# A change to a kernel

A Trainium2 kernel in raw Bass. Each change is traced through the code before it is run; then its result is given, and at the end why.

## The inputs

The reference program's inputs, by name, type and shape:

~~~text
L0_attn_x: float32 [4, 512, 128]
L0_attn_W_in: float32 [128, 512]
L0_attn_conv_w: float32 [256, 1, 4]
L0_attn_conv_b: float32 [256]
L0_attn_W_x: float32 [256, 32]
L0_attn_W_dt: float32 [256, 256]
L0_attn_b_dt: float32 [256]
L0_attn_A_log: float32 [16]
L0_attn_D: float32 [256]
L0_attn_W_out: float32 [256, 128]
L0_ffn_w_fc: float32 [512, 128]
L0_ffn_b_fc: float32 [512]
L0_ffn_w_proj: float32 [128, 512]
L0_ffn_b_proj: float32 [128]
~~~

## The kernel

This version passes the check below.

~~~python
import concourse.bass as bass
from concourse import mybir
from contextlib import ExitStack
def mamba_gated_ffn_kernel(
    nc: bass.Bass,
    x: bass.AP,
    W_in: bass.AP,
    conv_w: bass.AP,
    conv_b: bass.AP,
    W_x: bass.AP,
    W_dt: bass.AP,
    b_dt: bass.AP,
    A_log: bass.AP,
    D: bass.AP,
    W_out: bass.AP,
    w_fc: bass.AP,
    b_fc: bass.AP,
    w_proj: bass.AP,
    b_proj: bass.AP,
    out: bass.AP,
):
    f32 = mybir.dt.float32
    i32 = mybir.dt.int32
    bf16 = mybir.dt.bfloat16
    ALU = mybir.AluOpType
    ACT = mybir.ActivationFunctionType
    AXX = mybir.AxisListType.X
    P = 128
    B, S, DM = x.shape
    DI = W_dt.shape[0]
    NH = DI // P
    NS = A_log.shape[0]
    TAPS = conv_w.shape[2]
    PAD = TAPS - 1
    HID = w_fc.shape[0]
    KC = HID // P
    TB = S // P
    NB = B * TB
    QB = 32
    M_BITS = 3
    MAGIC = 1.5 * 2.0 ** (23 - M_BITS)
    EXP_MASK = 0x7F800000
    SIGN_OFF = 0x7FFFFFFF
    TINY = 2.0 ** -126
    EPS = 1e-5
    SPLIT = 3
    R = 2 * NS
    x_v = x.rearrange("b (k p) m -> b p k m", p=P)
    out_v = out.rearrange("b (k p) m -> b p k m", p=P)
    ctx = ExitStack()
    with ctx:
        def sb(name, shape, dt=f32):
            return ctx.enter_context(nc.sbuf_tensor(name, shape, dt))
        def sem(name):
            return ctx.enter_context(nc.semaphore(name))
        win = sb("win", [P, 2 * DI])
        wk = sb("wk", [P, TAPS, DI])
        taps = sb("taps", [P, NH, TAPS])
        cb = sb("cb", [P, NH])
        wx3 = sb("wx3", [P, NH, SPLIT, R])
        wdt = sb("wdt", [P, NH, DI])
        bdt = sb("bdt", [P, NH])
        alog = sb("alog", [P, NS])
        aexp = sb("aexp", [P, NS])
        aneg = sb("aneg", [P, NS])
        dskip = sb("dskip", [P, NH])
        diagd = sb("diagd", [P, NH, P])
        wout = sb("wout", [P, NH, DM])
        wfc = sb("wfc", [P, KC, DM])
        wpj = sb("wpj", [P, HID])
        wam = sb("wam", [P, 2 * HID // QB])
        wmg = sb("wmg", [P, 2 * HID // QB])
        wq = sb("wq", [P, 2, HID], bf16)
        wqT = sb("wqT", [P, 2, HID], bf16)
        bias = sb("bias", [SPLIT, HID + DM])
        bhi = sb("bhi", [SPLIT, 2, HID + DM], bf16)
        bres = sb("bres", [SPLIT, 2, HID + DM])
        later = sb("later", [SPLIT, 2])
        bsp = sb("bsp", [SPLIT, HID + DM], bf16)
        ones3 = sb("ones3", [SPLIT, P], bf16)
        ident = sb("ident", [P, P])
        identb = sb("identb", [P, P], bf16)
        sel = sb("sel", [SPLIT * R, R, P], bf16)
        xt = sb("xt", [P, NB, DM])
        xn = sb("xn", [P, NB, DM])
        stat = sb("stat", [P, NB, 6])
        mv = sb("mv", [P, NB, 2])
        std = sb("std", [P, NB])
        rstd = sb("rstd", [P, NB])
        eps = sb("eps", [P, 2])
        xam = sb("xam", [P, NB * DM // QB])
        xmg = sb("xmg", [P, NB * DM // QB])
        xqs = sb("xqs", [P, 2, NB, DM], bf16)
        xq, xqT = xqs[:, 0, :, :], xqs[:, 1, :, :]
        xnT = sb("xnT", [P, B * (PAD + S)])
        xnTb = xnT[:, :].rearrange("p (b s) -> p b s", b=B)
        xc = sb("xc", [P, NH, B, S])
        sz = sb("sz", [P, NH, B, S])
        dts = sb("dts", [P, NH, B, S])
        spv = sb("spv", [P, NH, B, S])
        dtu = spv
        bct = sb("bct", [2 * R, S])
        parts = sb("parts", [SPLIT * R, B, S], bf16)
        hf = sb("hf", [P, 2, TB, HID])
        ham = sb("ham", [P, 2, TB * HID // QB])
        hmg = sb("hmg", [P, 2, TB * HID // QB])
        hq = sb("hq", [P, 2, TB, HID], bf16)
        hqT = sb("hqT", [P, TB, KC, P], bf16)
        g = xn
        cw = hq[:, 0, :, :].rearrange("p a c -> p (a c)").bitcast(f32)
        wtmp = hqT[:, :, :, :].rearrange("p a c t -> p (a c t)").bitcast(f32)
        RB, RH, RC = 4, 2, 4
        bsb = sb("bsb", [P, RB, S])
        dbu = sb("dbu", [P, RB, NH * S])
        hb = xnT[:, 0:RH * NH * S].rearrange("p (r s) -> p r s", r=RH)
        hc = hf[:, :, :, :].rearrange("p a t m -> p (a t m)").rearrange("p (r s) -> p r s", r=RC)
        xin = dbu[:, :, :].rearrange("p r s -> p (r s)")[:, 0:(B - 1) * NH * (PAD + S)].rearrange(
            "p (b h s) -> p b h s", b=B - 1, h=NH)
        yg = sb("yg", [P, NH, S])
        ps = ctx.enter_context(nc.psum_tensor("ps", [P, 8, S], f32))
        ld_x = [sem(f"ld_x{b}") for b in range(B)]
        ld_in = sem("ld_in")
        ld_w = sem("ld_w")
        s_id = sem("s_id")
        s_ident = sem("s_ident")
        s_sel = sem("s_sel")
        s_wk = sem("s_wk")
        s_wm = sem("s_wm")
        s_hm = sem("s_hm")
        s_dtu = sem("s_dtu")
        s_dbu = sem("s_dbu")
        s_v = sem("s_v")
        s_var = sem("s_var")
        s_xn = sem("s_xn")
        s_xmg = sem("s_xmg")
        s_xq = sem("s_xq")
        s_wmg = sem("s_wmg")
        s_wq = sem("s_wq")
        s_bsp = sem("s_bsp")
        s_aneg = sem("s_aneg")
        s_diag = sem("s_diag")
        s_pad = sem("s_pad")
        s_conv = sem("s_conv")
        s_parts = sem("s_parts")
        s_abs = sem("s_abs")
        s_dt = sem("s_dt")
        s_hmg = sem("s_hmg")
        s_hq = sem("s_hq")
        s_scan = sem("s_scan")
        s_hc = sem("s_hc")
        s_yfree = sem("s_yfree")
        s_og = sem("s_og")
        s_res = sem("s_res")
        s_std = sem("s_std")
        s_tev = sem("s_tev")
        s_u = sem("s_u")
        s_mev = sem("s_mev")
        s_vev = sem("s_vev")
        s_hi = sem("s_hi")
        s_gev = sem("s_gev")
        s_g = sem("s_g")
        s_aexp = sem("s_aexp")
        s_spe = sem("s_spe")
        s_ln = sem("s_ln")
        s_bsb = sem("s_bsb")
        s_da = sem("s_da")
        s_tps = sem("s_tps")
        s_mps = sem("s_mps")
        s_vps = sem("s_vps")
        s_bcps = sem("s_bcps")
        s_gps = sem("s_gps")
        s_bps = sem("s_bps")
        s_cps = sem("s_cps")
        s_sum = sem("s_sum")
        s_ops = sem("s_ops")
        s_out = sem("s_out")
        T_BANK, M_BANK, BC_BANK, V_BANK, G_BANK = (0, 1), (2, 3, 4), (5, 1, 5, 4), (6, 7), 0
        DA_BANK, BB_BANK, CB_BANK, Y_BANK, O_BANK = 0, 3, (4, 5), 6, 2
        CREDIT_SCAN, CREDIT_B, CREDIT_SUM = NH * RB, RB, NH * RC
        CREDIT_DA = CREDIT_SCAN - NH + 1
        LEAD, LEAD_COPY = 4, 2
        GATE_AT, PROJ_AT, FINAL_AT = 1, 3, 9
        SKIP_AT = 9
        SILU_AT, STEPS_AT = 15, 13
        BACK_AT = 0
        BACK_LAG = 4
        T_W, T_XQ = B, B + 2
        M_STEPS = ["in0", "in1", "in2", "in3", "fc0", "fc1", "fc2", "fc3"]
        V_STEPS = ["dt0", "dt1", "dt2", "hq0", "dt3", "hq1", "hq2", "hq3"]
        BACK = 2
        BACK_STEPS = [(b, j) for b in range(BACK, B) for j in range(NH + 1)]
        M_SLOTS, V_SLOTS = 2 * NH, NH
        assert M_SLOTS == TB and V_SLOTS == TB * KC // 8
        def in_part(b, i):
            return (i + NH) % M_SLOTS if b == 0 else i
        def m_slot(step, j):
            return M_SLOTS * M_STEPS.index(step) + j
        def v_slot(step, j):
            return V_SLOTS * V_STEPS.index(step) + j
        def conv_done(b, k, j):
            return ((b - 1) * TAPS + k) * NH + j + 1
        def back_step(n):
            k, off = divmod(n - BACK_AT, 2)
            return BACK_STEPS[k] if off == 0 and 0 <= k < len(BACK_STEPS) else None
        def tbank(i):
            return ps[:, T_BANK[i % 2], :]
        def mbank(i):
            return ps[:, M_BANK[i % 3], :]
        def vbank(i):
            return ps[:, V_BANK[i % 2], :]
        def flat(ap):
            return ap.rearrange("p a c -> p (a c)")
        def blocks(ap):
            return ap.rearrange("p (a c) -> p a c", c=QB)
        def spread(ap):
            return ap.unsqueeze(2).broadcast_to([ap.shape[0], ap.shape[1], QB])
        block = ctx.enter_context(nc.Block())
        IN_LOADS = [
            (win[:, :], W_in),
            (cw, conv_w.rearrange("d o k -> o (d k)").broadcast_to([P, DI * TAPS])),
            (cb[:, :], conv_b.rearrange("(h p) -> p h", p=P)),
            (taps[:, :, :], conv_w.rearrange("(h p) o k -> p h (o k)", p=P)),
        ]
        W_LOADS = [
            (wfc[:, :, :], w_fc.rearrange("(c p) k -> p c k", p=P)),
            (wpj[:, :], w_proj),
            (bias[:, 0:HID], b_fc.unsqueeze(0).broadcast_to([SPLIT, HID])),
            (bias[:, HID:HID + DM], b_proj.unsqueeze(0).broadcast_to([SPLIT, DM])),
            (wdt[:, :, :], W_dt.rearrange("(h p) n -> p h n", p=P)),
            (bdt[:, :], b_dt.rearrange("(h p) -> p h", p=P)),
            (alog[:, :], A_log.unsqueeze(0).broadcast_to([P, NS])),
            (dskip[:, :], D.rearrange("(h p) -> p h", p=P)),
            (wout[:, :, :], W_out.rearrange("(h p) n -> p h n", p=P)),
        ] + [(wx3[:, :, k, :], W_x.rearrange("(h p) n -> p h n", p=P)) for k in range(SPLIT)]
        IN_LOADED, LOADED = 16 * len(IN_LOADS), 16 * len(W_LOADS)
        @block.sync
        def _(sp):
            with nc.allow_non_contiguous_dma(reason="per-channel vectors, one element per partition"):
                sp.dma_start(xt[:, 0:TB, :], x_v[0]).then_inc(ld_x[0], 16)
                for dst, src in IN_LOADS:
                    sp.dma_start(dst, src).then_inc(ld_in, 16)
                for b in range(1, B):
                    sp.dma_start(xt[:, b * TB:(b + 1) * TB, :], x_v[b]).then_inc(ld_x[b], 16)
                for dst, src in W_LOADS:
                    sp.dma_start(dst, src).then_inc(ld_w, 16)
            for b in range(B):
                sp.wait_ge(s_res, b + 1)
                sp.dma_start(out_v[b], xt[:, b * TB:(b + 1) * TB, :]).then_inc(s_out, 16)
            sp.wait_ge(s_out, 16 * B)
        @block.gpsimd
        def _(pool):
            pool.memset(ident[:, :], 0.0).then_inc(s_id, 1)
            pool.memset(ones3[:, :], 1.0).then_inc(s_id, 1)
            pool.wait_ge(s_id, 1)
            pool.affine_select(out=ident[:, :], in_=ident[:, :], compare_op=ALU.not_equal, fill=1.0, base=0,
                               pattern=[[-1, P]], channel_multiplier=1).then_inc(s_ident, 1)
            pool.wait_ge(s_ident, 1)
            pool.tensor_copy(identb[:, :], ident[:, :]).then_inc(s_ident, 1)
            pool.wait_ge(ld_in, IN_LOADED)
            pool.tensor_tensor(wk[:, :, :], win[:, 0:DI].unsqueeze(1).broadcast_to([P, TAPS, DI]),
                               cw.rearrange("p (d k) -> p k d", k=TAPS), ALU.mult).then_inc(s_wk, 1)
            pool.wait_ge(s_wmg, 1)
            pool.tensor_tensor(blocks(wtmp[:, 0:HID]), blocks(flat(wfc[:, :, :])), spread(wmg[:, 0:HID // QB]),
                               ALU.add).then_inc(s_wm, 1)
            pool.tensor_tensor(blocks(wtmp[:, HID:2 * HID]), blocks(wpj[:, :]), spread(wmg[:, HID // QB:]),
                               ALU.add).then_inc(s_wm, 1)
            pool.memset(sel[:, :, :], 0.0).then_inc(s_id, 1)
            pool.wait_ge(s_id, 3)
            for k in range(SPLIT):
                pool.affine_select(out=sel[:, :, :], in_=sel[:, :, :], compare_op=ALU.not_equal, fill=1.0,
                                   base=-R * k, pattern=[[-1, R], [0, P]], channel_multiplier=1).then_inc(s_sel, 1)
                pool.wait_ge(s_sel, k + 1)
            for b in range(B):
                pool.wait_ge(s_hmg, b + 1)
                pool.tensor_tensor(blocks(flat(hf[:, b % 2, :, :])), blocks(flat(hf[:, b % 2, :, :])), spread(hmg[:, b % 2, :]),
                                   ALU.add).then_inc(s_hm, 1)
                if b == 0:
                    pool.wait_ge(s_wk, 1)
                if b >= 2:
                    pool.wait_ge(s_vps, v_slot(f"hq{b - 2}", V_SLOTS - 1) + 1)
                pool.wait_ge(s_hm, b + 1)
                pool.tensor_tensor(blocks(flat(hq[:, b % 2, :, :])), blocks(flat(hf[:, b % 2, :, :])),
                                   spread(hmg[:, b % 2, :]), ALU.subtract).then_inc(s_hq, 1)
            def dbu_unit(b, n, unit, ready):
                pool.wait_ge(s_dtu, ready)
                pool.wait_ge(s_bsb, unit)
                pool.tensor_tensor(dbu[:, n % RB, :].rearrange("p (h s) -> p h s", h=NH), dtu[:, :, b, :],
                                   bsb[:, n % RB, :].unsqueeze(1).broadcast_to([P, NH, S]),
                                   ALU.mult).then_inc(s_dbu, 1)
            for n in range(NS):
                dbu_unit(0, n, n + 1, 1)
            with pool.Fori(1, B) as b:
                for n in range(NS):
                    dbu_unit(b, n, pool.snap(pool.to_reg(b * NS + (n + 1))), B)
        @block.scalar
        def _(act):
            act.wait_ge(s_pad, 2)
            act.activation(eps[:, 1:2], eps[:, 0:1], ACT.Sqrt).then_inc(s_std, 1)
            def deviation(b):
                act.wait_ge(s_var, b + 1)
                act.activation(std[:, b * TB:(b + 1) * TB], mv[:, b * TB:(b + 1) * TB, 1], ACT.Sqrt,
                               bias=eps[:, 0:1]).then_inc(s_std, 1)
            def t_out(i, dst, src):
                act.wait_ge(s_tps, i + 1)
                act.activation(dst, src, ACT.Copy).then_inc(s_tev, 1)
            def x_out(b):
                t_out(b, xnTb[:, b, PAD:PAD + S], tbank(b))
            def silus(b):
                for at in range(2 * NH):
                    i, j = m_slot(f"in{b}", at), in_part(b, at)
                    act.wait_ge(s_mps, i + 1)
                    if j < NH and b >= 1:
                        act.activation(xin[:, b - 1, j, PAD:PAD + S], mbank(i), ACT.Copy).then_inc(s_mev, 1)
                    elif j < NH:
                        act.activation(xc[:, j, b, :], mbank(i), ACT.Silu, bias=cb[:, j:j + 1]).then_inc(s_mev, 1)
                    else:
                        act.activation(sz[:, j - NH, b, :], mbank(i), ACT.Silu).then_inc(s_mev, 1)
            def conv_silu(b):
                for j in range(NH):
                    act.wait_ge(s_conv, conv_done(b, TAPS - 1, j))
                    act.activation(xc[:, j, b, :], xc[:, j, b, :], ACT.Silu, bias=cb[:, j:j + 1]).then_inc(s_u, 1)
            def gelus(b):
                if b >= 2:
                    act.wait_ge(s_hq, b - 1)
                for j in range(TB):
                    i = m_slot(f"fc{b}", j)
                    act.wait_ge(s_mps, i + 1)
                    act.activation(hf[:, b % 2, j, :], mbank(i), ACT.Gelu).then_inc(s_mev, 1)
            def hq_out(b, j):
                i = v_slot(f"hq{b}", j)
                src = vbank(i) if b < BACK else ps[:, O_BANK, :]
                act.wait_ge(s_vps, i + 1)
                act.activation(hqT[:, 2 * j:2 * j + 2, :, :],
                               src.bitcast(bf16).rearrange("p (a c t) -> p a c t", a=2, c=KC),
                               ACT.Copy).then_inc(s_vev, 1)
            def g_out(b):
                act.wait_ge(s_gps, b + 1)
                act.activation(g[:, b * TB:(b + 1) * TB, :],
                               ps[:, G_BANK if b < BACK else O_BANK, :].rearrange("p (a c) -> p a c", c=DM),
                               ACT.Copy).then_inc(s_gev, 1)
            def bc_out(b):
                act.wait_ge(s_bcps, b + 1)
                act.activation(parts[:, b, :], ps[0:SPLIT * R, BC_BANK[b], :], ACT.Copy).then_inc(s_hi, 1)
            def dt_out(b):
                for j in range(NH):
                    i = v_slot(f"dt{b}", j)
                    act.wait_ge(s_vps, i + 1)
                    act.activation(spv[:, j, b, :], vbank(i), ACT.Identity, bias=bdt[:, j:j + 1]).then_inc(s_vev, 1)
            def sp_exp(b):
                act.wait_ge(s_abs, b + 1)
                act.activation(dts[:, :, b, :], dts[:, :, b, :], ACT.Exp, scale=-1.0).then_inc(s_spe, 1)
            def sp_ln(b):
                act.wait_ge(s_spe, b + 1)
                act.activation(dts[:, :, b, :], dts[:, :, b, :], ACT.Ln, bias=1.0).then_inc(s_ln, 1)
            def silu_ffn():
                act.wait_ge(s_gev, B)
                act.activation(g[:, :, :], g[:, :, :], ACT.Silu).then_inc(s_g, 1)
            def b_copy(unit, n):
                act.wait_ge(s_bps, unit + 1)
                act.activation(bsb[:, n % RB, :], ps[:, BB_BANK, :], ACT.Copy).then_inc(s_bsb, 1)
            deviation(0)
            x_out(0)
            deviation(1)
            x_out(1)
            deviation(2)
            deviation(3)
            act.wait_ge(ld_in, IN_LOADED)
            silus(0)
            x_out(2)
            silus(1)
            x_out(3)
            silus(2)
            silus(3)
            for k in range(2):
                t_out(T_W + k, wqT[:, k, :], tbank(T_W + k).bitcast(bf16)[:, 0:HID])
            for b in range(B):
                t_out(T_XQ + b, xqT[:, b * TB:(b + 1) * TB, :],
                      tbank(T_XQ + b).bitcast(bf16)[:, 0:S].rearrange("p (a c) -> p a c", c=P))
            conv_silu(1)
            gelus(0)
            gelus(1)
            act.wait_ge(ld_w, LOADED)
            dt_out(0)
            bc_out(0)
            conv_silu(2)
            conv_silu(3)
            dt_out(1)
            gelus(2)
            dt_out(2)
            gelus(3)
            for j in range(V_SLOTS):
                hq_out(0, j)
            bc_out(1)
            dt_out(3)
            act.activation(aexp[:, :], alog[:, :], ACT.Exp).then_inc(s_aexp, 1)
            sp_exp(0)
            g_out(0)
            sp_exp(1)
            sp_exp(2)
            for j in range(V_SLOTS):
                hq_out(1, j)
            sp_exp(3)
            sp_ln(0)
            bc_out(2)
            g_out(1)
            sp_ln(1)
            b_copy(0, 0)
            sp_ln(2)
            bc_out(3)
            b_copy(1, 1)
            sp_ln(3)
            def batch(b, last, reg):
                for n in range(NS):
                    ahead = n + LEAD_COPY
                    if not (reg or last) and back_step(n - BACK_LAG):
                        batch_of, j = back_step(n - BACK_LAG)
                        if j < V_SLOTS:
                            hq_out(batch_of, j)
                        else:
                            g_out(batch_of)
                    if n == SILU_AT and not (reg or last):
                        silu_ffn()
                    if ahead < NS or not last:
                        b_copy(b * NS + ahead, ahead)
                    for j in range(NH):
                        seen = b * (NH * NS) + (NH * n + j + CREDIT_DA)
                        if reg:
                            seen = act.snap(act.to_reg(seen))
                        act.wait_ge(s_aneg, 1)
                        act.wait_ge(s_scan, seen)
                        act.activation(ps[:, DA_BANK + j, 1:S], dts[:, j, b, 1:S], ACT.Exp,
                                       scale=aneg[:, n:n + 1]).then_inc(s_da, 1)
            act.wait_ge(s_dt, 1)
            batch(0, False, False)
            act.wait_ge(s_dt, B)
            with act.Fori(1, B - 1) as b:
                batch(b, False, True)
            batch(B - 1, True, False)
        @block.vector
        def _(v):
            chain = [0]
            def link(ins):
                chain[0] += 1
                ins.then_inc(s_v, 1)
            def linked():
                v.wait_ge(s_v, chain[0])
            v.memset(xnTb[:, :, 0:PAD], 0.0).then_inc(s_pad, 1)
            v.memset(xin[:, :, :, 0:PAD], 0.0)
            v.memset(eps[:, 0:1], EPS).then_inc(s_pad, 1)
            def stats(b):
                v.wait_ge(ld_x[b], 16)
                for k in range(b * TB, (b + 1) * TB):
                    link(v.bn_stats(stat[:, k, :], xt[:, k, :]))
                linked()
                for k in range(b * TB, (b + 1) * TB):
                    last = v.bn_aggr(mv[:, k, :], stat[:, k, :])
                last.then_inc(s_var, 1)
            def normalise(b):
                v.wait_ge(s_std, b + 2)
                link(v.reciprocal(rstd[:, b * TB:(b + 1) * TB], std[:, b * TB:(b + 1) * TB]))
                v.wait_ge(s_var, b + 1)
                linked()
                for k in range(b * TB, (b + 1) * TB):
                    v.tensor_scalar(xn[:, k, :], xt[:, k, :], mv[:, k, 0:1], rstd[:, k:k + 1],
                                    ALU.subtract, ALU.mult).then_inc(s_xn, 1)
            for b in range(B):
                stats(b)
                normalise(b)
            def exponent(am, mg, done):
                link(v.tensor_scalar(am.bitcast(i32), am.bitcast(i32), EXP_MASK, None, ALU.bitwise_and))
                linked()
                v.tensor_scalar(mg, am, TINY, MAGIC, ALU.max, ALU.mult).then_inc(done, 1)
            v.wait_ge(ld_w, LOADED)
            link(v.tensor_reduce(wam[:, 0:HID // QB], blocks(flat(wfc[:, :, :])), AXX, ALU.max,
                                 apply_absolute_value=True))
            link(v.tensor_reduce(wam[:, HID // QB:], blocks(wpj[:, :]), AXX, ALU.max, apply_absolute_value=True))
            linked()
            exponent(wam[:, :], wmg[:, :], s_wmg)
            v.wait_ge(s_xn, NB)
            link(v.tensor_reduce(xam[:, :], blocks(flat(xn[:, :, :])), AXX, ALU.max, apply_absolute_value=True))
            linked()
            exponent(xam[:, :], xmg[:, :], s_xmg)
            v.wait_ge(s_xmg, 1)
            link(v.tensor_tensor(blocks(flat(hf[:, 0, :, :])), blocks(flat(xn[:, :, :])), spread(xmg[:, :]), ALU.add))
            linked()
            v.tensor_tensor(blocks(flat(xq)), blocks(flat(hf[:, 0, :, :])), spread(xmg[:, :]), ALU.subtract).then_inc(s_xq, 1)
            v.wait_ge(s_wm, 2)
            v.wait_ge(s_wmg, 1)
            for k in range(2):
                v.tensor_tensor(blocks(wq[:, k, :]), blocks(wtmp[:, k * HID:(k + 1) * HID]),
                                spread(wmg[:, k * (HID // QB):(k + 1) * (HID // QB)]),
                                ALU.subtract).then_inc(s_wq, 1)
            v.wait_ge(s_ident, 1)
            link(v.tensor_scalar(later[:, 0:1], ident[0:SPLIT, 0:1], 1.0, None, ALU.subtract))
            link(v.tensor_scalar(later[:, 1:2], ident[0:SPLIT, 2:3], -1.0, None, ALU.mult))
            res = bias
            for k in range(SPLIT - 1):
                link(v.tensor_copy(bhi[:, k, :], res[:, :] if k == 0 else res))
                linked()
                link(v.scalar_tensor_tensor(bres[:, k, :], bhi[:, k, :], later[:, k:k + 1],
                                            res[:, :] if k == 0 else res, ALU.mult, ALU.add))
                linked()
                res = bres[:, k, :]
            v.tensor_copy(bsp[:, :], res).then_inc(s_bsp, 1)
            def conv(b):
                for k in range(TAPS):
                    for j in range(NH):
                        src = xin[:, b - 1, j, k:k + S]
                        if k == 0:
                            v.wait_ge(s_mev, m_slot(f"in{b}", j) + 1)
                            ins = v.tensor_scalar(xc[:, j, b, :], src, taps[:, j, 0:1], None, ALU.mult)
                        else:
                            v.wait_ge(s_conv, conv_done(b, k - 1, j))
                            ins = v.scalar_tensor_tensor(xc[:, j, b, :], src, taps[:, j, k:k + 1], xc[:, j, b, :],
                                                         ALU.mult, ALU.add)
                        ins.then_inc(s_conv, 1)
            for k in range(NH):
                diag = v.tensor_scalar(diagd[:, k, :], ident[:, :], dskip[:, k:k + 1], None, ALU.mult)
            diag.then_inc(s_diag, 1)
            def hidden_exponents(b):
                v.wait_ge(s_mev, m_slot(f"fc{b}", TB - 1) + 1)
                link(v.tensor_reduce(ham[:, b % 2, :], blocks(flat(hf[:, b % 2, :, :])), AXX, ALU.max,
                                     apply_absolute_value=True))
                if b >= 2:
                    v.wait_ge(s_hq, b - 1)
                linked()
                exponent(ham[:, b % 2, :], hmg[:, b % 2, :], s_hmg)
            def split(b):
                v.wait_ge(s_hi, b + 1)
                link(v.tensor_tensor(bct[:, :], ps[0:2 * R, BC_BANK[b], :], parts[0:2 * R, b, :], ALU.subtract))
                linked()
                link(v.tensor_copy(parts[0:2 * R, b, :], bct[:, :]))
                linked()
                link(v.tensor_tensor(bct[0:R, :], bct[0:R, :], parts[0:R, b, :], ALU.subtract))
                linked()
                v.tensor_copy(parts[0:R, b, :], bct[0:R, :]).then_inc(s_parts, 1)
            def magnitude(b):
                v.wait_ge(s_vev, v_slot(f"dt{b}", NH - 1) + 1)
                v.tensor_scalar(dts[:, :, b, :].bitcast(i32), spv[:, :, b, :].bitcast(i32), SIGN_OFF, None,
                                ALU.bitwise_and).then_inc(s_abs, 1)
            def time_steps(b):
                v.wait_ge(s_ln, b + 1)
                v.scalar_tensor_tensor(dts[:, :, b, :], spv[:, :, b, :], 0.0, dts[:, :, b, :],
                                       ALU.max, ALU.add).then_inc(s_dt, 1)
                v.wait_ge(s_dt, b + 1)
                v.tensor_tensor(dtu[:, :, b, :], dts[:, :, b, :], xc[:, :, b, :], ALU.mult).then_inc(s_dtu, 1)
            conv(1)
            conv(2)
            hidden_exponents(0)
            conv(3)
            hidden_exponents(1)
            magnitude(0)
            split(0)
            magnitude(1)
            hidden_exponents(2)
            magnitude(2)
            hidden_exponents(3)
            v.wait_ge(s_parts, 1)
            split(1)
            magnitude(3)
            v.wait_ge(s_aexp, 1)
            v.tensor_scalar(aneg[:, :], aexp[:, :], -1.0, None, ALU.mult).then_inc(s_aneg, 1)
            time_steps(0)
            v.wait_ge(s_parts, 2)
            split(2)
            v.wait_ge(s_gev, BACK)
            v.wait_ge(s_parts, 2)
            v.memset(ps[:, DA_BANK:DA_BANK + NH, 0:1], 0.0).then_inc(s_scan, CREDIT_SCAN)
            v.memset(yg[:, 0, 0:1], 0.0).then_inc(s_dbu, CREDIT_B)
            v.memset(yg[:, 0, 1:2], 0.0).then_inc(s_yfree, NH)
            v.memset(yg[:, 0, 2:3], 0.0).then_inc(s_sum, CREDIT_SUM)
            v.wait_ge(s_parts, B - 1)
            split(B - 1)
            v.wait_ge(s_mev, M_SLOTS * len(M_STEPS))
            def scan(b, n, j):
                if j == 0:
                    v.wait_ge(s_dbu, b * NS + n + 1 + CREDIT_B)
                v.wait_ge(s_da, b * (NH * NS) + NH * n + j + 1)
                v.tensor_tensor_scan(hb[:, n % RH, j * S:(j + 1) * S], ps[:, DA_BANK + j, :],
                                     dbu[:, n % RB, j * S:(j + 1) * S],
                                     0.0, ALU.mult, ALU.add).then_inc(s_scan, 1)
            def product(b, n):
                v.wait_ge(s_cps, b * NS + n + 1)
                v.wait_ge(s_scan, b * (NH * NS) + NH * (n + 1) + CREDIT_SCAN)
                v.wait_ge(s_sum, b * (NH * NS) + NH * (n + 1))
                v.tensor_tensor(hc[:, n % RC, :].rearrange("p (h s) -> p h s", h=NH),
                                hb[:, n % RH, :].rearrange("p (h s) -> p h s", h=NH),
                                ps[:, CB_BANK[n % 2], :].unsqueeze(1).broadcast_to([P, NH, S]),
                                ALU.mult).then_inc(s_hc, 1)
            def gate(b):
                v.wait_ge(s_sum, (b + 1) * (NH * NS) + CREDIT_SUM)
                for j in range(NH):
                    v.tensor_tensor(yg[:, j, :], sz[:, j, b, :], ps[:, Y_BANK + j, :], ALU.mult).then_inc(s_yfree, 1)
            def final(b):
                v.wait_ge(s_g, 1)
                v.wait_ge(s_ops, b * TB + TB)
                gb, xb = g[:, bass.ds(b * TB, TB), :], xt[:, bass.ds(b * TB, TB), :]
                v.tensor_tensor(gb, gb, ps[:, O_BANK, :].rearrange("p (a c) -> p a c", c=DM),
                                ALU.mult).then_inc(s_og, 1)
                v.wait_ge(s_og, b + 1)
                v.tensor_tensor(xb, xb, gb, ALU.add).then_inc(s_res, 1)
            def batch(b, first):
                for n in range(NS):
                    if n >= RH or not first:
                        v.wait_ge(s_hc, b * NS + (n - RH) + 1)
                    for j in range(NH):
                        scan(b, n, j)
                    if n >= 1:
                        product(b, n - 1)
                    elif not first:
                        product(b - 1, NS - 1)
                    if first and n == 0:
                        time_steps(1)
                    if first and n == STEPS_AT:
                        for later_batch in range(2, B):
                            time_steps(later_batch)
                    if n == GATE_AT and not first:
                        gate(b - 1)
                    if n == FINAL_AT and not first:
                        final(b - 1)
            batch(0, True)
            with v.Fori(1, B) as b:
                batch(b, False)
            product(B - 1, NS - 1)
            gate(B - 1)
            final(B - 1)
        @block.tensor
        def _(pe):
            def x_turn(b):
                pe.wait_ge(s_xn, TB * (b + 1))
                if b >= 2:
                    pe.wait_ge(s_tev, b - 1)
                for k in range(TB):
                    mm = pe.transpose(tbank(b)[:, k * P:(k + 1) * P], xn[:, b * TB + k, :], ident[:, :])
                mm.then_inc(s_tps, 1)
            def m_free(i):
                if i >= len(M_BANK):
                    pe.wait_ge(s_mev, i - len(M_BANK) + 1)
            def v_free(i):
                if i >= len(V_BANK):
                    pe.wait_ge(s_vev, i - len(V_BANK) + 1)
            def in_proj(b):
                pe.wait_ge(s_tev, b + 1)
                for at in range(2 * NH):
                    i, j = m_slot(f"in{b}", at), in_part(b, at)
                    m_free(i)
                    if j < NH and b == 0:
                        if j == 0:
                            pe.wait_ge(s_wk, 1)
                        for k in range(TAPS):
                            mm = pe.matmul(mbank(i), wk[:, k, j * P:(j + 1) * P], xnTb[:, b, k:k + S],
                                           start=(k == 0), stop=(k == TAPS - 1))
                    else:
                        mm = pe.matmul(mbank(i), win[:, j * P:(j + 1) * P], xnTb[:, b, PAD:PAD + S],
                                       start=True, stop=True)
                    mm.then_inc(s_mps, 1)
            def turn(i, srcs):
                pe.wait_ge(s_tev, i - 1)
                dst = tbank(i).bitcast(bf16)
                for k, src in enumerate(srcs):
                    mm = pe.transpose(dst[:, k * P:(k + 1) * P], src, identb[:, :])
                mm.then_inc(s_tps, 1)
            def fc(b):
                pe.wait_ge(s_tev, T_XQ + b + 1)
                for j in range(TB):
                    i = m_slot(f"fc{b}", j)
                    m_free(i)
                    pe.matmul(mbank(i), ones3[:, :], bsp[:, 0:HID], start=True, stop=False)
                    pe.matmul(mbank(i), xqT[:, b * TB + j, :], wqT[:, 0, :], start=False,
                              stop=True).then_inc(s_mps, 1)
            def hq_turn(b, j):
                pe.wait_ge(s_hq, b + 1)
                i = v_slot(f"hq{b}", j)
                if b < BACK:
                    v_free(i)
                    dst = vbank(i).bitcast(bf16)
                else:
                    pe.wait_ge(s_vev, i)
                    pe.wait_ge(s_gev, b)
                    dst = ps[:, O_BANK, :].bitcast(bf16)
                for a in range(2):
                    for c in range(KC):
                        o = (a * KC + c) * P
                        mm = pe.transpose(dst[:, o:o + P], hq[:, b % 2, 2 * j + a, c * P:(c + 1) * P], identb[:, :])
                mm.then_inc(s_vps, 1)
            def proj(b):
                pe.wait_ge(s_vev, v_slot(f"hq{b}", V_SLOTS - 1) + 1)
                if b >= 1:
                    pe.wait_ge(s_gev, b)
                else:
                    pe.wait_ge(s_tev, T_XQ + B)
                for t in range(TB):
                    dst = ps[:, G_BANK if b < BACK else O_BANK, t * DM:(t + 1) * DM]
                    pe.matmul(dst, ones3[:, :], bsp[:, HID:HID + DM], start=True, stop=False)
                    for c in range(KC):
                        mm = pe.matmul(dst, hqT[:, t, c, :], wqT[:, 1, c * P:(c + 1) * P],
                                       start=False, stop=(c == KC - 1))
                mm.then_inc(s_gps, 1)
            def u_ready(b):
                if b >= 1:
                    pe.wait_ge(s_u, NH * b)
                else:
                    pe.wait_ge(s_mev, m_slot(f"in{b}", 2 * NH - 1) + 1)
            def bc(b):
                u_ready(b)
                if b >= 2:
                    pe.wait_ge(s_parts, b - 1)
                for k in range(NH):
                    mm = pe.matmul(ps[0:SPLIT * R, BC_BANK[b], :], wx3[:, k, :, :].rearrange("p a r -> p (a r)"),
                                   xc[:, k, b, :], start=(k == 0), stop=(k == NH - 1))
                mm.then_inc(s_bcps, 1)
            def dt(b):
                u_ready(b)
                for j in range(NH):
                    i = v_slot(f"dt{b}", j)
                    v_free(i)
                    for k in range(NH):
                        mm = pe.matmul(vbank(i), wdt[:, k, j * P:(j + 1) * P], xc[:, k, b, :],
                                       start=(k == 0), stop=(k == NH - 1))
                    mm.then_inc(s_vps, 1)
            def spread_b(b, n):
                pe.matmul(ps[:, BB_BANK, :], sel[:, n, :], parts[:, b, :], start=True, stop=True).then_inc(s_bps, 1)
            pe.wait_ge(s_ident, 2)
            x_turn(0)
            x_turn(1)
            pe.wait_ge(ld_in, IN_LOADED)
            in_proj(0)
            x_turn(2)
            in_proj(1)
            x_turn(3)
            in_proj(2)
            in_proj(3)
            for k in range(2):
                pe.wait_ge(s_wq, k + 1)
                turn(T_W + k, [wq[:, k, c * P:(c + 1) * P] for c in range(KC)])
            pe.wait_ge(s_xq, 1)
            for b in range(B):
                turn(T_XQ + b, [xq[:, b * TB + k, :] for k in range(TB)])
            pe.wait_ge(s_bsp, 1)
            pe.wait_ge(s_id, 2)
            fc(0)
            fc(1)
            dt(0)
            bc(0)
            dt(1)
            fc(2)
            dt(2)
            fc(3)
            for j in range(V_SLOTS):
                hq_turn(0, j)
            bc(1)
            dt(3)
            proj(0)
            for j in range(V_SLOTS):
                hq_turn(1, j)
            bc(2)
            proj(1)
            pe.wait_ge(s_mev, M_SLOTS * len(M_STEPS))
            pe.wait_ge(s_parts, 1)
            pe.wait_ge(s_sel, SPLIT)
            spread_b(0, 0)
            bc(3)
            pe.wait_ge(s_bsb, 1)
            spread_b(0, 1)
            def spread_c(b, n):
                pe.matmul(ps[:, CB_BANK[n % 2], :], sel[:, NS + n, :], parts[:, b, :],
                          start=True, stop=True).then_inc(s_cps, 1)
            def skip(b, j):
                pe.matmul(ps[:, Y_BANK + j, :], diagd[:, j, :], xc[:, j, b, :], start=False, stop=False,
                          skip_group_check=True)
            def add_up(n, j):
                pe.matmul(ps[:, Y_BANK + j, :], ident[:, :], hc[:, n % RC, j * S:(j + 1) * S],
                          start=(n == 0), stop=(n == NS - 1), skip_group_check=True).then_inc(s_sum, 1)
            def out_proj(b, t):
                pe.wait_ge(s_yfree, (b + 2) * NH)
                for k in range(NH):
                    mm = pe.matmul(ps[:, O_BANK, t * DM:(t + 1) * DM], yg[:, k, t * P:(t + 1) * P],
                                   wout[:, k, :], start=(k == 0), stop=(k == NH - 1))
                mm.then_inc(s_ops, 1)
            def batch(b, last, first=False):
                for n in range(NS):
                    ahead = n + len(CB_BANK)
                    if ahead < NS or not last:
                        pe.wait_ge(s_hc, b * NS + (n + 1))
                        spread_c(b + ahead // NS, ahead % NS)
                    ahead = n + LEAD
                    if ahead < NS or not last:
                        pe.wait_ge(s_bsb, b * NS + ahead)
                        spread_b(b + ahead // NS, ahead % NS)
                    if n == 0:
                        pe.wait_ge(s_yfree, (b + 1) * NH)
                    for j in range(NH):
                        pe.wait_ge(s_hc, b * NS + (n + 1))
                        add_up(n, j)
                    if SKIP_AT <= n < SKIP_AT + NH:
                        skip(b, n - SKIP_AT)
                    if first and back_step(n):
                        batch_of, j = back_step(n)
                        if j < V_SLOTS:
                            hq_turn(batch_of, j)
                        else:
                            proj(batch_of)
                    if PROJ_AT <= n < PROJ_AT + TB and not first:
                        out_proj(b - 1, n - PROJ_AT)
            for n in range(LEAD_COPY, LEAD):
                pe.wait_ge(s_bsb, n)
                spread_b(0, n)
                if n == LEAD_COPY:
                    pe.wait_ge(s_parts, B)
                    for m in range(len(CB_BANK)):
                        spread_c(0, m)
            pe.wait_ge(s_vev, v_slot(f"hq{BACK}", 0))
            pe.wait_ge(s_diag, 1)
            batch(0, False, first=True)
            with pe.Fori(1, B - 1) as b:
                batch(b, False)
            batch(B - 1, True)
            for t in range(TB):
                out_proj(B - 1, t)
_INS = ['L0_attn_x', 'L0_attn_W_in', 'L0_attn_conv_w', 'L0_attn_conv_b', 'L0_attn_W_x', 'L0_attn_W_dt',
        'L0_attn_b_dt', 'L0_attn_A_log', 'L0_attn_D', 'L0_attn_W_out', 'L0_ffn_w_fc', 'L0_ffn_b_fc',
        'L0_ffn_w_proj', 'L0_ffn_b_proj']
_OUTS = [((4, 512, 128), 'float32')]
def kernel(**inputs):
    import numpy as _np
    import concourse.bacc as _bacc
    from concourse import mybir as _mybir
    from concourse.bass_utils import run_bass_kernel_spmd as _run
    nc = _bacc.Bacc("TRN2", target_bir_lowering=False, num_devices=1)
    arrays, args = {}, []
    for name in _INS:
        a = _np.ascontiguousarray(inputs[name])
        arrays[f"in_{name}_dram"] = a
        args.append(nc.dram_tensor(f"in_{name}_dram", a.shape, _mybir.dt.from_np(a.dtype), kind="ExternalInput").ap())
    for i, (shape, dtype) in enumerate(_OUTS):
        dt = _mybir.dt.from_np(_np.dtype(dtype))
        args.append(nc.dram_tensor(f"out_{i}_dram", shape, dt, kind="ExternalOutput").ap())
    mamba_gated_ffn_kernel(nc, *args)
    r = _run(nc, [arrays], core_ids=[0])
    got = tuple(r.results[0][f"out_{i}_dram"] for i in range(len(_OUTS)))
    return got[0]
~~~

## The check

Each version is built for the chip and then run in the instruction-level simulator with its race detector on. The run must end, and the outputs must be finite and agree with the reference within bounds. A version can fail by a data race, a semaphore race, a deadlock, NaN or inf, wrong values, a read of memory that it has not written, or a refusal by the build. The simulator fills memory that was never written with NaN and refuses most reads of bytes that still belong to an earlier tile. The race detector takes semaphore waits and drains, with what follows from them, as order. Queue order serves between TensorE's matmuls and transposes, except in the row-tile case below; on another engine it does not order a compute instruction's write after an earlier compute instruction's read, whatever the distance. It also counts as data races, when nothing orders them, two engines on one PSUM bank and 32-partition quadrant, reads included; two matmuls from different row tiles of one tiling mode into one bank and quadrant; and two Pool instructions in which different Q7 cores both read or both write the same 16 partitions, the cores being counted from each operand's start partition. A wait on an engine's compute instruction covers its earlier compute instructions. Most reads of SBUF or PSUM bytes last written under another tensor's name are refused, padding included.

## Change 1, to the kernel above

~~~diff
--- before.py
+++ after.py
@@ -178,7 +178,7 @@
         DA_BANK, BB_BANK, CB_BANK, Y_BANK, O_BANK = 0, 3, (4, 5), 6, 2
         CREDIT_SCAN, CREDIT_B, CREDIT_SUM = NH * RB, RB, NH * RC
         CREDIT_DA = CREDIT_SCAN - NH + 1
-        LEAD, LEAD_COPY = 4, 2
+        LEAD, LEAD_COPY = 4, 1
         GATE_AT, PROJ_AT, FINAL_AT = 1, 3, 9
         SKIP_AT = 9
         SILU_AT, STEPS_AT = 15, 13
@@ -805,7 +805,7 @@
             for n in range(LEAD_COPY, LEAD):
                 pe.wait_ge(s_bsb, n)
                 spread_b(0, n)
-                if n == LEAD_COPY:
+                if n == 2:
                     pe.wait_ge(s_parts, B)
                     for m in range(len(CB_BANK)):
                         spread_c(0, m)
~~~

### Trace

1. Hunk 1 sets `LEAD, LEAD_COPY = 4, 1` (was 4, 2). It touches the ACT copy index `ahead = n + LEAD_COPY`, the PE loop `range(LEAD_COPY, LEAD)`, PSUM bank 3 (`BB_BANK`), the `bsb` slots, `s_bps` and `s_bsb`. Hunk 2 replaces `if n == LEAD_COPY` by `if n == 2`, touching `s_parts`, `spread_c` and banks 4 and 5.

2. Sizes: `M_SLOTS == TB` with S = 512 gives TB = 4 and NH = 2. RB = 4. `GATE_AT`, `FINAL_AT` and `SILU_AT = 15` need NS of at least 16, and SPLIT * 2 * NS = 96 rows at NS = 16 fits 128 partitions. B = 4.

3. PE side of bank 3, before the loop, is unchanged: `spread_b(0, 0)` brings `s_bps` to 1, `bc(3)` runs, then `pe.wait_ge(s_bsb, 1)` and `spread_b(0, 1)` bring `s_bps` to 2. The loop now runs n = 1, 2, 3 where it ran n = 2, 3. At n = 1: `pe.wait_ge(s_bsb, 1)`, already met, then `spread_b(0, 1)` a second time, so `s_bps` is 3. At n = 2 the wait is 2 and `s_bps` becomes 4. At n = 3 the wait is 3 and `s_bps` becomes 5.

4. ACT side: `b_copy(0, 0)` and `b_copy(1, 1)` are still written out before `batch`. `b_copy(1, 1)` waits `s_bps` >= 2, then reads bank 3 into `bsb[:, 1, :]`, and its end makes `s_bsb` 2. In `batch(0, ...)` at n = 0, `ahead` is now 1, so `b_copy(1, 1)` runs again and makes `s_bsb` 3. At n = 1 unit 2 is copied and `s_bsb` is 4.

5. Is the repeated matmul ordered against the first copy of unit 1? The matmul waits only on `s_bsb` >= 1, which is the end of copy 0. The copy waits on `s_bps` >= 2, which the first `spread_b(0, 1)` gives. Nothing makes the repeated write wait for `s_bsb` >= 2. The two touch all of bank 3 in the same quadrants from TensorE and ScalarE. The Trainium skill's PSUM page says any two engines on one bank and quadrant at once collide, with no stall by the hardware. This pair is unordered.

6. Could another wait close it? Between the two `spread_b(0, 1)` calls the PE program has only the definitions and the already met wait. ACT's `bc_out(3)` before its copy waits on `s_bcps`, which PE passes earlier, so it orders PE before ACT and not the reverse. It stays open on every schedule.

7. The counts after that are shifted too. PE's n = 2 write of unit 2 waits `s_bsb` >= 2, while ACT's second `b_copy(1, 1)` needs only `s_bps` >= 2, so that copy also meets the n = 2 write unordered. From then on `b_copy(2, 2)` waits `s_bps` >= 3, which is the repeated unit 1.

8. Pool side: `dbu_unit(0, n, n + 1, 1)` for n = 2 waits `s_bsb` >= 3, which the second copy of unit 1 now satisfies. Slot `bsb[:, 2, :]` is written only by the next copy, at ACT n = 1. So Pool can read a never written slot, and for n = 1 it can read slot 1 while ACT rewrites it. Both come later than the bank 3 pair.

9. Is there a hang first? PE at n = 3 needs `s_bsb` 3, given by ACT's n = 0 copy, whose wait of 2 is met. PE `batch` n = 0 needs `s_bsb` 4, given by ACT n = 1, whose `s_bps` >= 3 is met; ACT's n = 0 exponentials wait `s_scan` 7 and 8 against a credit of 8. Progress continues there.

10. Hunk 2 keeps `s_parts` >= B and the two `spread_c` calls at n = 2, between units 2 and 3 as before. Unit 1 needs only `parts` of batch 0, covered by `s_parts` >= 1. This part closes.

11. Ranking: the unordered write and read of bank 3 between PE's repeated `spread_b(0, 1)` and ACT's first `b_copy(1, 1)` is certain and earliest. Unwritten `bsb` slot 2 and off-by-one units follow. The forecast is a data race on bank 3.

Verdict before the run: it fails with a data race (chance of passing: 2 in 100).

### Result

The version failed with a data race.

~~~text
PsumBankConflict: PSUM bank conflict (core 0): Activation READ(ps) and the earlier PE WRITE(ps) both use PSUM bank 3, partitions 0-31, and nothing orders them: the earlier instruction is PE instruction #193 and engine Activation is only synchronized with PE instructions through #192.
Prior Instruction I-2087 :  PE Matmult wait:S[s_bsb]>=1 out=[dt.float32@ps_set+1536:[[4096, 128], [1, 512]]] in=[dt.bfloat16@parts_set:[[2048, 96], [1, 512]], dt.bfloat16@sel_set+128:[[4096, 96], [1, 128]]] start_tensor_calc=True stop_tensor_calc=True tile_size=(128, 128) tile_position=(0, 0)  update:S[s_bps]++1
Current Instruction I-470 : ACT Activation wait:S[s_bps]>=2 out=[dt.float32@bsb_set+512:[[2048, 128], [1, 512]]] in=[dt.float32@ps_set+1536:[[4096, 128], [1, 512]], 0, 1, 0] func=ActivationFunctionType.Copy  update:S[s_bsb]++1
~~~

## Trying a fix

Step 5 found it. PE instruction #193 is the repeated `spread_b(0, 1)`, waiting `s_bsb` >= 1; Activation's first `b_copy(1, 1)`, waiting `s_bps` >= 2, is synchronized only through #192. Both use bank 3, partitions 0-31. Unit 1 needs one spread and one copy.

~~~diff
--- before.py
+++ after.py
@@ -408,5 +408,4 @@
             sp_ln(2)
             bc_out(3)
-            b_copy(1, 1)
             sp_ln(3)
             def batch(b, last, reg):
@@ -803,5 +802,5 @@
                     if PROJ_AT <= n < PROJ_AT + TB and not first:
                         out_proj(b - 1, n - PROJ_AT)
-            for n in range(LEAD_COPY, LEAD):
+            for n in range(LEAD_COPY + 1, LEAD):
                 pe.wait_ge(s_bsb, n)
                 spread_b(0, n)
~~~

Each unit is now spread and copied once: unit k's copy waits `s_bps` >= k + 1, and the next spread waits `s_bsb` >= k + 1. The risk is a deadlock, since unit 2's copy now follows ScalarE's first exponentials. Those need `s_scan` 7 and 8, which the credit supplies. Unit n + 3 follows exponentials n + 1, which need only scans through n. Slot reuse in `bsb` and `dbu` is ordered later than before, so a pass is likely. Chance of passing: 93 in 100.

The patched version passed the check.

The pass confirms that one spread and one copy per unit order bank 3, and that the later copies deadlock nowhere in the simulator; it settles nothing about a chip. The patch cures the fault and keeps `LEAD_COPY` = 1, with no wait added. The try's "Activation's first `b_copy(1, 1)`" goes beyond the message: both copies of unit 1 wait for 2 and write `bsb_set+512`.

## Why change 1 failed

Two engines on one PSUM bank and quadrant need an order between them; the message and the Trainium skill's PSUM page both give this rule. Before the change the PE loop began at unit 2 and waited `s_bsb` >= 2, the end of copy 1. On a chip, accesses that overlap raise a collision error and can return wrong reads, by that page; this was not run on a chip.

The trace in hindsight. Step 5 decided it and holds: the message shows its two waits on bank 3, and also the 96 rows of step 2. Step 7's further unordered write and step 8's early read of `bsb` slot 2 follow from the same shifted counts; the run stopped before showing either. The patched version has neither: ACT's first copy in `batch` is unit 1 and raises `s_bsb` to 2, and the copy of unit 2 at n = 1 raises it to 3, just what Pool's unit for n = 2 waits for.

To carry over. When a lead constant starts a loop after steps primed by hand, check on each engine that the loop's first index equals the number of units primed there, and that each write of the shared PSUM bank waits for the copy of the unit before it.
